# A change to a kernel

A Trainium2 kernel in Tile. Each change is traced through the code before it is run; then its result is given, and at the end why.

## The inputs

The reference program's inputs, by name, type and shape:

~~~text
L0_attn_hidden_states: float32 [4, 256, 256]
L0_attn_w_qkv: float32 [768, 256]
L0_attn_q_norm_w: float32 [256]
L0_attn_k_norm_w: float32 [256]
L0_attn_w_o: float32 [256, 256]
L0_ffn_w_up_q: int32 [1024, 256]
L0_ffn_w_up_scale: float32 [1024, 4]
L0_ffn_b_up: float32 [1024]
L0_ffn_w_up_lora_a: float32 [256, 16]
L0_ffn_w_up_lora_b: float32 [16, 1024]
L0_ffn_w_down_q: int32 [256, 1024]
L0_ffn_w_down_scale: float32 [256, 16]
L0_ffn_b_down: float32 [256]
L0_ffn_w_down_lora_a: float32 [1024, 16]
L0_ffn_w_down_lora_b: float32 [16, 256]
L1_attn_W_xproj: float32 [160, 256]
L1_attn_b_xproj: float32 [160]
L1_attn_W_dt: float32 [256, 128]
L1_attn_b_dt: float32 [256]
L1_attn_A_log: float32 [256, 16]
L1_ffn_ln1_w: float32 [256]
L1_ffn_ln2_w: float32 [256]
L1_ffn_Wq: float32 [256, 4096]
L1_ffn_Wk: float32 [256, 512]
L1_ffn_Wv: float32 [256, 512]
L1_ffn_Wo: float32 [4096, 256]
L1_ffn_Wr: float32 [256, 32]
L1_ffn_expert_bias: float32 [32]
L1_ffn_Wg: float32 [32, 256, 128]
L1_ffn_Wu: float32 [32, 256, 128]
L1_ffn_Wd: float32 [32, 128, 256]
L1_ffn_Wsg: float32 [256, 128]
L1_ffn_Wsu: float32 [256, 128]
L1_ffn_Wsd: float32 [128, 256]
~~~

## The kernel

This version passes the check below. Parts that the changes do not touch are left out, as marked.

~~~python
import math
from contextlib import ExitStack
import concourse.bass as bass
from concourse import mybir
from concourse.masks import make_identity
from concourse._compat import with_exitstack
F32 = mybir.dt.float32
I32 = mybir.dt.int32
BF16 = mybir.dt.bfloat16
AF = mybir.ActivationFunctionType
ALU = mybir.AluOpType
AX = mybir.AxisListType
SYNC = mybir.DependencyInfo(mybir.DependencyClass.Sync, mybir.DependencyReason.DATA)
P = 128
B = 4
S = 256
D = 256
ORDER = mybir.DependencyInfo(mybir.DependencyClass.NoSync, mybir.DependencyReason.SCHED_ONLY)
NT = B * S // P
BIG = 1e30
TINY = 2.0**-24
NH0 = 16
HD0 = 16
FF = 1024
DR = 128
NS = 16
NH = 32
KVH = 4
HD = 128
NE = 32
TOPK = 8
CAP = B * S
FEWEST = B * S * TOPK // P
TILES = FEWEST + NE - 1
STEP = 4
ROW = D + NE + 1
SUMS = 3
PAIRS = NH // 2
OPEN_AT = 22
@with_exitstack
def block_kernel(ctx: ExitStack, tc, out, a):
    nc = tc.nc
    V, A, G, T = nc.vector, nc.scalar, nc.gpsimd, nc.tensor
    const = ctx.enter_context(tc.tile_pool(name="const", bufs=1, side="left"))
    stat = ctx.enter_context(tc.tile_pool(name="stat", bufs=4, side="left"))
    l1w = ctx.enter_context(tc.tile_pool(name="l1w", bufs=1, side="left"))
    gen = ctx.enter_context(tc.tile_pool(name="gen", bufs=8, side="left"))
    dram = ctx.enter_context(tc.tile_pool(name="dram", bufs=1, space=bass.MemoryType.DRAM))
    psum = ctx.enter_context(tc.tile_pool(name="psum", bufs=2, space=bass.MemoryType.PSUM))
    def ps(name, tag="w"):
        return psum.tile([P, 512], F32, tag=tag, name=name, bufs=5 if tag == "w" else 3)
    def g2(name, dtype=F32):
        return gen.tile([P, 512], dtype, tag="g2", name=name)
    def halves(t):
        return t.rearrange("p (t d) -> p t d", t=2)
    def load(pool, src, shape, name, dtype=F32, bufs=None):
        t = pool.tile(shape, dtype, tag=name, name=name, bufs=bufs)
        nc.sync.dma_start(out=t, in_=src)
        return t
    A.preload_act_table_set("natural_log_exp_and_others")
    x = const.tile([P, NT, D], F32, tag="x", name="x")
    x_dram = a["x"].rearrange("(t p) d -> p t d", p=P)
    def load_x(b):
        nc.sync.dma_start(out=x[:, 2 * b : 2 * b + 2, :], in_=x_dram[:, 2 * b : 2 * b + 2, :])
    load_x(0)
    early = ExitStack()
    l0w = early.enter_context(tc.tile_pool(name="l0w", bufs=1, side="right"))
    wqkv = load(l0w, a["wqkvT"].rearrange("(c p) n -> p c n", p=P), [P, 2, 3 * D], "wqkv")
    rc0 = load(l0w, a["rope0c"].rearrange("p (t k d) -> p t k d", t=2, k=2), [P, 2, 2, HD0], "rc0")
    rs0 = load(l0w, a["rope0s"].rearrange("p (t k d) -> p t k d", t=2, k=2), [P, 2, 2, HD0], "rs0")
    qkw = load(l0w, a["qkw"].partition_broadcast(P), [P, 2 * D], "qkw")
    wo0 = load(l0w, a["woT"].rearrange("(c p) n -> p c n", p=P), [P, 2, D], "wo0")
    ident = const.tile([P, P], F32, tag="ident", name="ident")
    make_identity(nc, ident)
    masks = const.tile([P, 4 * P], F32, tag="masks", name="masks")
    G.memset(masks, 0.0)
    for c in (1, 3):
        G.affine_select(
            out=masks[:, c * P : (c + 1) * P], in_=masks[:, c * P : (c + 1) * P],
            pattern=[[-1, P]], compare_op=ALU.is_ge, fill=BIG, base=0, channel_multiplier=1,
        )
    G.affine_select(
        out=masks[:, 2 * P : 3 * P], in_=masks[:, 2 * P : 3 * P],
        pattern=[[1, P]], compare_op=ALU.is_gt, fill=BIG, base=0, channel_multiplier=-1,
    )
    mask_first = masks[:, P : 2 * P]
    mask_window = masks[:, 2 * P : 4 * P]
    mask_causal = masks[:, 0 : 2 * P]
    ones16 = const.tile([P, P], BF16, tag="ones16", name="ones16")
    before16 = const.tile([P, P], BF16, tag="before16", name="before16")
    G.memset(ones16, 1.0)
    G.memset(before16, 1.0)
    G.affine_select(
        out=before16, in_=before16, pattern=[[1, P]], compare_op=ALU.is_gt, fill=0.0,
        base=0, channel_multiplier=-1,
    )
    part = const.tile([P, 1], F32, tag="part", name="part")
    parti = const.tile([P, 1], I32, tag="parti", name="parti")
    G.iota(parti, pattern=[[0, 1]], base=0, channel_multiplier=1)
    G.tensor_copy(part, parti)
    enum = const.tile([P, NE], F32, tag="enum", name="enum")
    enumi = const.tile([P, NE], I32, tag="enumi", name="enumi")
    G.iota(enumi, pattern=[[1, NE]], base=0, channel_multiplier=0)
    G.tensor_copy(enum, enumi)
    base1 = const.tile([P, NE], F32, tag="base1", name="base1")
    V.tensor_scalar(base1, enum, float(CAP), 1.0, ALU.mult, ALU.add)
    ones_ne = const.tile([P, NE], F32, tag="ones_ne", name="ones_ne")
    V.memset(ones_ne, 1.0)
    chosen = const.tile([P, NE], F32, tag="chosen", name="chosen")
    V.memset(chosen, 0.0)
    slots = dram.tile([NE * CAP, ROW], F32, tag="slots", name="slots")
    sums = [dram.tile([CAP + P, D], F32, tag=f"sum{j}", name=f"sum{j}") for j in range(SUMS)]
    def rsqrt(ve, n, name):
        y = stat.tile([P, n], F32, tag=f"rsq_y{n}", name=f"{name}_y")
        t = stat.tile([P, n], F32, tag=f"rsq_t{n}", name=f"{name}_t")
        r = stat.tile([P, n], F32, tag=f"rsq_r{n}", name=f"{name}_r")
        A.activation(t, ve, AF.Ln)
        A.activation(y, t, AF.Exp, scale=-0.5)
        V.tensor_tensor(t, y, y, ALU.mult)
        V.tensor_tensor(t, t, ve, ALU.mult)
        V.tensor_scalar(t, t, -0.5, 1.5, ALU.mult, ALU.add)
        V.tensor_tensor(r, y, t, ALU.mult)
        return r
    def layer_norm(dst, src, name):
        st = stat.tile([P, 2, 6], F32, tag="ln_st", name=f"{name}_st")
        mv = stat.tile([P, 2, 2], F32, tag="ln_mv", name=f"{name}_mv")
        ve = stat.tile([P, 2], F32, tag="ln_ve", name=f"{name}_ve")
        for t in range(2):
            V.bn_stats(st[:, t, :], src[:, t, :])
            V.bn_aggr(mv[:, t, :], st[:, t, :])
        V.tensor_scalar(ve, mv[:, :, 1], 1e-5, None, ALU.add)
        r = rsqrt(ve, 2, name)
        for t in range(2):
            V.tensor_scalar(
                dst[:, t, :], src[:, t, :], mv[:, t, 0:1], r[:, t : t + 1], ALU.subtract, ALU.mult
            )
    def rms_scale(src, eps, name):
        ss = stat.tile([P, 2], F32, tag="rms_ss", name=f"{name}_ss")
        ve = stat.tile([P, 2], F32, tag="rms_ve", name=f"{name}_ve")
        junk = g2(f"{name}_junk")
        for t in range(2):
            A.activation(junk[:, 0:D], src[:, t, :], AF.Square, accum_out=ss[:, t : t + 1])
        V.tensor_scalar(ve, ss, 1.0 / D, eps, ALU.mult, ALU.add)
        return rsqrt(ve, 2, name)
    def transposed(src, name):
        pt = halves(ps(name))
        for t in range(2):
            for c in range(2):
                T.transpose(
                    pt[:, c, t * P : (t + 1) * P], src[:, t, c * P : (c + 1) * P], ident
                )
        return pt
    def rows(b):
        return x[:, 2 * b : 2 * b + 2, :]
    w_up = l0w.tile([P, 2, FF], F32, tag="w_up", name="w_up")
    w_dn = l0w.tile([P, FF // P, D], F32, tag="w_dn", name="w_dn")
    def dequantise(deq):
        up_a = load(deq, a["upaT"], [16, D], "up_a")
        up_b = load(deq, a["upb"], [16, FF], "up_b")
        dn_a = load(deq, a["dnaT"], [16, FF], "dn_a")
        dn_b = load(deq, a["dnb"], [16, D], "dn_b")
        dnq = a["dnq"].rearrange("(c p) d -> p c d", p=P)
        dns = a["dns"].rearrange("(c j) d -> j c d", j=2)
        for c in range(2):
            for h in range(2):
                cols = slice(h * 512, (h + 1) * 512)
                q, s = g2(f"upq{c}_{h}", I32), g2(f"ups{c}_{h}")
                nc.sync.dma_start(out=q, in_=a["upq"][c * P : (c + 1) * P, cols])
                for j in range(2):
                    nc.sync.dma_start(
                        out=s[j * 64 : (j + 1) * 64, :],
                        in_=a["ups"][2 * c + j, cols].partition_broadcast(64),
                    )
                V.scalar_tensor_tensor(s, q, -7.5, s, ALU.add, ALU.mult)
                pl = ps(f"lora_up{c}_{h}")
                T.matmul(pl, up_a[:, c * P : (c + 1) * P], up_b[:, cols], start=True, stop=True)
                V.tensor_tensor(w_up[:, c, cols], s, pl, ALU.add)
                yield
        for k in range(4):
            q, s = halves(g2(f"dnq{k}", I32)), halves(g2(f"dns{k}"))
            nc.sync.dma_start(out=q, in_=dnq[:, 2 * k : 2 * k + 2, :])
            for j in range(2):
                nc.sync.dma_start(
                    out=s[j * 64 : (j + 1) * 64, :, :],
                    in_=dns[j][2 * k : 2 * k + 2, :].partition_broadcast(64),
                )
            V.scalar_tensor_tensor(s, q, -7.5, s, ALU.add, ALU.mult)
            pl = halves(ps(f"lora_dn{k}"))
            for i in range(2):
                r = 2 * k + i
                T.matmul(pl[:, i, :], dn_a[:, r * P : (r + 1) * P], dn_b, start=True, stop=True)
            V.tensor_tensor(w_dn[:, 2 * k : 2 * k + 2, :], s, pl, ALU.add)
            yield
    l0 = early.enter_context(tc.tile_pool(name="l0", bufs=1, side="right"))
    def l0_project(b, seq):
        xn = halves(g2(f"l0_xn{b}"))
        layer_norm(xn, rows(b), f"l0_ln{b}")
        pT = transposed(xn, f"l0_pT{b}")
        xT = halves(g2(f"l0_xT{b}"))
        A.copy(xT, pT)
        v_sb = l0.tile([P, 2, D], F32, tag="v", name=f"l0_v{b}", bufs=2)
        qT = [l0.tile([P, S], F32, tag="qkT", name=f"l0_qT{b}_{j}", bufs=11) for j in range(4)]
        kT = [l0.tile([P, S], F32, tag="qkT", name=f"l0_kT{b}_{j}", bufs=11) for j in range(4)]
        for t in range(2):
            tok = slice(t * P, (t + 1) * P)
            pqk = ps(f"l0_pqk{b}_{t}")
            pv = ps(f"l0_pv{b}_{t}")[:, :D]
            for c in range(2):
                T.matmul(pqk, xT[:, c, tok], wqkv[:, c, 0 : 2 * D], start=c == 0, stop=c == 1)
            for c in range(2):
                T.matmul(pv, xT[:, c, tok], wqkv[:, c, 2 * D :], start=c == 0, stop=c == 1)
            A.copy(v_sb[:, t, :], pv)
            r = rms_scale(halves(pqk), 1e-6, f"l0_rms{b}_{t}")
            yield
            qn = g2(f"l0_qn{b}_{t}").rearrange("p (k h d) -> p k h d", k=2, h=NH0)
            qf = qn.rearrange("p k h d -> p k (h d)")
            for k in range(2):
                V.scalar_tensor_tensor(
                    qf[:, k, :], pqk[:, k * D : (k + 1) * D], r[:, k : k + 1],
                    qkw[:, k * D : (k + 1) * D], ALU.mult, ALU.mult,
                )
            t1 = g2(f"l0_t1{b}_{t}").rearrange("p (k h d) -> p k h d", k=2, h=NH0)
            t2 = g2(f"l0_t2{b}_{t}").rearrange("p (k h d) -> p k h d", k=2, h=NH0)
            half = HD0 // 2
            def table(tab, lo, n):
                return tab[:, t, :, lo : lo + n].unsqueeze(2).to_broadcast([P, 2, NH0, n])
            V.tensor_tensor(t1, qn, table(rc0, 0, HD0), ALU.mult)
            V.tensor_tensor(t2[:, :, :, 0:half], qn[:, :, :, half:], table(rs0, 0, half), ALU.mult)
            V.tensor_tensor(
                t2[:, :, :, half:], qn[:, :, :, 0:half], table(rs0, half, half), ALU.mult
            )
            for k, dst in ((0, qT), (1, kT)):
                pad = pads[k]
                G.tensor_tensor(pad[:, :, 0:HD0], t1[:, k], t2[:, k], ALU.add)
                ptr = ps(f"l0_ptr{b}_{t}_{k}").rearrange("p (j t) -> p j t", j=4)
                src = pad.rearrange("p (j h) d -> p j (h d)", j=4)
                for j in range(4):
                    T.transpose(ptr[:, j, :], src[:, j, :], ident)
                for j in range(4):
                    if k == 0:
                        V.tensor_copy(dst[j][:, tok], ptr[:, j, :])
                    else:
                        A.copy(dst[j][:, tok], ptr[:, j, :])
            yield
        low = l0.tile([P, NH0, 2], F32, tag="low", name=f"l0_low{b}", bufs=2)
        den = l0.tile([P, 2, NH0], F32, tag="den", name=f"l0_den{b}", bufs=2)
        av = ps(f"l0_av{b}", "acc").rearrange("p (t h d) -> p t h d", t=2, h=NH0)
        seq.update(qT=qT, kT=kT, v=v_sb, low=low, den=den, av=av)
    def l0_softmax(b, h, seq):
        low, den = seq["low"], seq["den"]
        j, r0 = h // 4, 32 * (h % 4)
        part = slice(r0, r0 + HD0)
        qT, kT = seq["qT"][j], seq["kT"][j]
        sc = ps(f"l0_sc{b}_{h}")
        T.matmul(sc[:, 0:P], qT[part, 0:P], kT[part, 0:P], start=True, stop=True)
        T.matmul(sc[:, P : 3 * P], qT[part, P:S], kT[part, :], start=True, stop=True)
        pr = l0.tile([P, 3 * P], F32, tag="pr", name=f"l0_pr{b}_{h}", bufs=3)
        for t, cols, mask in ((0, slice(0, P), mask_first), (1, slice(P, 3 * P), mask_window)):
            V.tensor_tensor_reduce(
                pr[:, cols], sc[:, cols], mask, 1.0, 3.0e38,
                ALU.add, ALU.min, low[:, h, t : t + 1],
            )
            A.activation(
                pr[:, cols], pr[:, cols], AF.Exp, scale=-1.0,
                bias=low[:, h, t : t + 1], accum_out=den[:, t, h : h + 1],
            )
        return pr
    def l0_flip(b, h, pr):
        ptr = ps(f"l0_ppt{b}_{h}")
        for i in range(3):
            T.transpose(ptr[:, i * P : (i + 1) * P], pr[:, i * P : (i + 1) * P], ident)
        prT = l0.tile([P, 3 * P], F32, tag="prT", name=f"l0_prT{b}_{h}", bufs=2)
        if h % 2 == 0:
            V.tensor_copy(prT, ptr[:, : 3 * P])
        else:
            A.copy(prT, ptr[:, : 3 * P])
        return prT
    def l0_values(b, h, seq, prT):
        v_sb, av = seq["v"], seq["av"]
        hc = slice(h * HD0, (h + 1) * HD0)
        T.matmul(av[:, 0, h, :], prT[:, 0:P], v_sb[:, 0, hc], start=True, stop=True)
        T.matmul(av[:, 1, h, :], prT[:, P : 2 * P], v_sb[:, 0, hc], start=True, stop=False)
        T.matmul(av[:, 1, h, :], prT[:, 2 * P :], v_sb[:, 1, hc], start=False, stop=True)
    def l0_close(b, seq):
        rden = stat.tile([P, 2, NH0], F32, tag="rden", name=f"l0_rden{b}")
        V.reciprocal(rden, seq["den"])
        o = halves(g2(f"l0_o{b}"))
        V.tensor_tensor(
            o.rearrange("p t (h d) -> p t h d", h=NH0), seq["av"],
            rden.unsqueeze(3).to_broadcast([P, 2, NH0, HD0]), ALU.mult,
        )
        pT = transposed(o, f"l0_poT{b}")
        oT = halves(g2(f"l0_oT{b}"))
        A.copy(oT, pT)
        po = halves(ps(f"l0_po{b}"))
        for t in range(2):
            for c in range(2):
                T.matmul(
                    po[:, t, :], oT[:, c, t * P : (t + 1) * P], wo0[:, c, :],
                    start=c == 0, stop=c == 1,
                )
        V.tensor_tensor(rows(b), rows(b), po, ALU.add)
    def l0_attention(b):
        seq = {}
        yield from l0_project(b, seq)
        prs, prTs = {}, {}
        for h in range(NH0 + 3):
            if h < NH0:
                prs[h] = l0_softmax(b, h, seq)
            if 0 <= h - 2 < NH0:
                prTs[h - 2] = l0_flip(b, h - 2, prs.pop(h - 2))
            if h >= 3:
                l0_values(b, h - 3, seq, prTs.pop(h - 3))
            yield
        l0_close(b, seq)
    def feed_forward(b):
        xn = halves(g2(f"ff_xn{b}"))
        layer_norm(xn, rows(b), f"ff_ln{b}")
        pT = transposed(xn, f"ff_pT{b}")
        xT = halves(g2(f"ff_xT{b}"))
        A.copy(xT, pT)
        G.tensor_tensor(rows(b), rows(b), b_dn.unsqueeze(1).to_broadcast([P, 2, D]), ALU.add)
        yield
        pd = halves(ps(f"ff_pd{b}", "acc"))
        NF = FF // P
        for f2 in range(NF // 2):
            pu = halves(ps(f"ff_pu{b}_{f2}"))
            hT = halves(l0.tile([P, 2 * S], F32, tag="hT", name=f"ff_hT{b}_{f2}", bufs=2))
            for i in range(2):
                f = 2 * f2 + i
                for c in range(2):
                    T.matmul(
                        pu[:, i, :], w_up[:, c, f * P : (f + 1) * P], xT[:, c, :],
                        start=c == 0, stop=c == 1,
                    )
            for i in range(2):
                f = 2 * f2 + i
                A.activation(hT[:, i, :], pu[:, i, :], AF.Relu, bias=b_up[:, f : f + 1])
            for i in range(2):
                f = 2 * f2 + i
                for t in range(2):
                    T.matmul(
                        pd[:, t, :], hT[:, i, t * P : (t + 1) * P], w_dn[:, f, :],
                        start=f == 0 and t == 0, stop=f == NF - 1 and t == 1,
                        skip_group_check=True,
                    )
            yield
        V.tensor_tensor(rows(b), rows(b), pd, ALU.add)
    def scan(b):
        xn = halves(g2(f"sm_xn{b}"))
        layer_norm(xn, rows(b), f"sm_ln{b}")
        pT = transposed(xn, f"sm_pT{b}")
        xT = halves(g2(f"sm_xT{b}"))
        A.copy(xT, pT)
        pr = ps(f"sm_pr{b}")
        for c in range(2):
            T.matmul(pr[:, 0:S], wx[:, c, 0:DR], xT[:, c, :], start=c == 0, stop=c == 1)
        for c in range(2):
            T.matmul(pr[:96, S:], wx[:, c, DR:], xT[:, c, :], start=c == 0, stop=c == 1)
        dr = g2(f"sm_dr{b}")[:, 0:S]
        A.activation(dr, pr[:, 0:S], AF.Identity, bias=bx1)
        bcf = g2(f"sm_bcf{b}")
        A.activation(bcf[:96, 0:S], pr[:96, S:], AF.Identity, bias=bx2)
        bc = sw.tile([96, S], BF16, tag="bc", name=f"sm_bc{b}", bufs=2)
        V.tensor_copy(bc, bcf[:96, 0:S])
# ... lines 366 to 371 left out
        dt = halves(sw.tile([P, 2 * S], F32, tag="dt", name=f"sm_dt{b}"))
        u = halves(sw.tile([P, 2 * S], F32, tag="u", name=f"sm_u{b}"))
# ... lines 374 to 381 left out
        A.activation(e, e, AF.Exp, scale=-1.0)
# ... lines 383 to 391 left out
        y = ps(f"sm_y{b}", "acc")
        for n in range(NS):
# ... lines 394 to 405 left out
            w = sw.tile([P, 2, S], F32, tag="w", name=f"sm_w{b}_{n}", bufs=2)
            V.tensor_tensor(w, u, pbc[:, 0:1, :].to_broadcast([P, 2, S]), ALU.mult)
            hs = sw.tile([P, 2, S], F32, tag="hs", name=f"sm_h{b}_{n}", bufs=2)
# ... lines 409 to 412 left out
            hc = sw.tile([P, 2, S], F32, tag="hc", name=f"sm_hc{b}_{n}", bufs=2)
# ... lines 414 to 418 left out
        py = halves(ps(f"sm_py{b}"))
# ... lines 420 to 425 left out
    def rope(src, which, name):
# ... lines 427 to 429 left out
        t1 = halves(l1.tile([P, 2 * S], F32, tag="t", name=f"{name}_t1", bufs=3))[:, :n, :]
        t2 = halves(l1.tile([P, 2 * S], F32, tag="t", name=f"{name}_t2", bufs=3))[:, :n, :]
        dst = l1.tile([P, n, S], F32, tag=f"rot{n}", name=f"{name}_rot", bufs=2)
# ... lines 433 to 440 left out
    def open1(b):
        xn = l1.tile([P, 2, D], F32, tag="xn", name=f"at_xn{b}", bufs=2)
# ... lines 443 to 447 left out
        pT = transposed(hn, f"at_pT{b}")
        hT = l1.tile([P, 2, S], F32, tag="hT", name=f"at_hT{b}", bufs=2)
        for c in range(2):
            A.activation(hT[:, c, :], pT[:, c, :], AF.Copy, scale=ln1[:, c : c + 1])
        v_sb = l1.tile([P, 2, KVH * HD], F32, tag="v", name=f"at_v{b}", bufs=2)
# ... lines 453 to 460 left out
    def keys(b, g, hT):
        pk = ps(f"at_pk{b}_{g}")[:, :S].unsqueeze(1)
        for c in range(2):
            T.matmul(
                pk[:, 0, :], wk[:, c, g * HD : (g + 1) * HD], hT[:, c, :],
                start=c == 0, stop=c == 1,
            )
        return rope(pk, 1, f"at_k{b}_{g}")
    wq_dram = a["Wq"].rearrange("(c p) n -> p c n", p=P)
    wo_dram = a["Wo"].rearrange("(h p) n -> p h n", p=P)
    def queries(b, h0, hT):
        wq = l1.tile([P, 2, 2 * HD], F32, tag="wq", name=f"at_wq{b}_{h0}", bufs=3)
        nc.sync.dma_start(out=wq, in_=wq_dram[:, :, h0 * HD : (h0 + 2) * HD])
        pq = halves(ps(f"at_pq{b}_{h0}"))
        for i in range(2):
            for c in range(2):
                T.matmul(
                    pq[:, i, :], wq[:, c, i * HD : (i + 1) * HD], hT[:, c, :],
                    start=c == 0, stop=c == 1,
                )
        return rope(pq, 0, f"at_q{b}_{h0}")
    def outputs(b, h0):
        wo = l1.tile([P, 2, D], F32, tag="wo", name=f"at_wo{b}_{h0}", bufs=4)
        nc.sync.dma_start(out=wo, in_=wo_dram[:, h0 : h0 + 2, :])
        return wo
    scaled = []
    def softmax1(b, h0, qT, kT):
        nm = f"{b}_{h0}"
        low = stat.tile([P, 4], F32, tag="at_low", name=f"at_low{nm}")
        den = stat.tile([P, 4], F32, tag="at_den", name=f"at_den{nm}")
        rden = stat.tile([P, 4], F32, tag="at_rden", name=f"at_rden{nm}")
        prs = []
        spans = ((0, slice(0, P), mask_first), (1, slice(P, 3 * P), mask_causal))
        for i in range(2):
# ... lines 495 to 497 left out
            pr = l1.tile([P, 3 * P], F32, tag="pr", name=f"at_pr{nm}_{i}", bufs=5)
# ... lines 499 to 522 left out
    def flip1(b, h0, prs):
# ... lines 524 to 533 left out
        pT0 = l1.tile([P, 2, S], F32, tag="pT0", name=f"at_pT0{nm}", bufs=2)
        pT1 = l1.tile([P, 2, P], F32, tag="pT1", name=f"at_pT1{nm}", bufs=2)
# ... lines 536 to 538 left out
    def values1(b, h0, v_sb, pT):
        nm, g = f"{b}_{h0}", h0 // (NH // KVH)
        cols = slice(g * HD, (g + 1) * HD)
        pav = halves(ps(f"at_pav{nm}"))
        T.matmul(pav, v_sb[:, 0, cols], pT[0], start=True, stop=False)
        T.matmul(pav[:, :, P:], v_sb[:, 1, cols], pT[1], start=False, stop=True)
        oT = l1.tile([P, 2, S], F32, tag="oT", name=f"at_oT{nm}", bufs=2)
        A.copy(oT, pav)
        return oT
    def project1(h0, po, oT, wo):
        for i in range(2):
            for t in range(2):
                T.matmul(
                    po[:, t, :], oT[:, i, t * P : (t + 1) * P], wo[:, i, :],
                    start=h0 + i == 0 and t == 0, stop=h0 + i == NH - 1 and t == 1,
                    skip_group_check=True,
                )
    def zeros():
        fills = [slots[e * CAP : (e + 1) * CAP, :] for e in range(NE)]
        fills += [t[:, :] for t in sums]
        for i, dst in enumerate(fills):
            n = dst.shape[0] // P
            z = l1w.tile([P, ROW], F32, tag="zero", name=f"zero{i}")
            G.memset(z, 0.0)
            nc.sync.dma_start(
                out=dst.rearrange("(p k) d -> p k d", k=n),
                in_=z[:, 0 : dst.shape[1]].unsqueeze(1).to_broadcast([P, n, dst.shape[1]]),
            )
            yield
    def close1(b, xn, po):
# ... lines 569 to 571 left out
        row = l1w.tile([P, 2, ROW], F32, tag="row", name=f"mo_row{b}", bufs=2)
# ... lines 573 to 577 left out
        pT = transposed(row, f"mo_pT{b}")
# ... lines 579 to 581 left out
    NTL = TILES + 1
    def plan():
        c16 = stat.tile([P, NE], BF16, tag="mo_chosen16", name="plan_c16", bufs=1)
        V.tensor_copy(c16, chosen)
        pc = ps("plan_pc")[:, 0:NE]
        T.matmul(pc, ones16, c16, start=True, stop=True)
        def small(name, n=NE, dtype=F32):
            return end[0].tile([P, n], dtype, tag=f"plan_{name}", name=f"plan_{name}", bufs=1)
        count, tiles, cum, junk = small("count"), small("tiles"), small("cum"), small("junk")
        ti = small("ti", dtype=I32)
        ex, one, live = small("ex", 1), small("one"), small("live", 1)
# ... lines 593 to 615 left out
        pv = ps("plan_pv")[:, 0 : 3 * NTL].rearrange("p (q i) -> p q i", q=3)
# ... lines 617 to 621 left out
        which = end[0].tile([P, NTL], F32, tag="which", name="which", bufs=1)
        V.tensor_copy(which, pv[:, 1, :])
        arm = end[0].tile([1, 1], I32, tag="arm", name="arm", bufs=1)
        V.tensor_scalar(arm, total[0:1], float(STEP - 1 - FEWEST), None, ALU.add)
        V.tensor_scalar(arm, arm, STEP.bit_length() - 1, None, ALU.arith_shift_right)
        regs = end[0].tile([1, 2, NTL], I32, tag="regs", name="regs", bufs=1)
        V.tensor_copy(regs[:, 0, :], pv[0:1, 0, :])
        V.tensor_scalar(regs[:, 1, :], pv[0:1, 1, :], 2.0 * P, None, ALU.mult)
        lo = end[0].tile([P, NTL], F32, tag="lo", name="lo", bufs=1)
        hi = end[0].tile([P, NTL], F32, tag="hi", name="hi", bufs=1)
# ... lines 632 to 638 left out
    def route(b, row):
        nm = f"mo{b}"
        def small(name, shape=(P, 2, NE), dtype=F32):
            return stat.tile(list(shape), dtype, tag=f"mo_{name}", name=f"{nm}_{name}", bufs=1)
# ... lines 643 to 648 left out
        mask, mask16 = small("mask"), small("mask16", dtype=BF16)
        chosen16 = small("chosen16", (P, NE), BF16)
        wt, slot = row[:, :, D : D + NE], small("slot")
        top, tops = small("top", (P, 2, TOPK)), small("tops", (P, 2, TOPK))
        tot, rtot = small("tot", (P, 2)), small("rtot", (P, 2))
        A.activation(score, pl, AF.Exp, scale=-1.0)
# ... lines 655 to 678 left out
        at = small("at", (P, 2, TOPK), I32)
# ... lines 680 to 687 left out
        for t in range(2):
            for k in range(TOPK):
# ... lines 690 to 695 left out
                tc.add_manual_dep(inst, scaled[-1].name, ORDER, reason="spreads the transfers")
                scatters.append(inst)
                if k % 2:
                    yield
    def attention():
        work = [(b, h0) for b in range(B) for h0 in range(0, NH, 2)]
        seqs, kTs, pos = {0: open1(0)}, {}, {}
        qTs, prs, pTs, oTs, wos = {}, {}, {}, {}, {}
        routing = iter(())
        for i in range(len(work) + 4):
            if i < len(work):
                b, h0 = work[i]
                if h0 % (NH // KVH) == 0:
                    kTs[b, h0 // (NH // KVH)] = keys(b, h0 // (NH // KVH), seqs[b][1])
                qTs[i] = queries(b, h0, seqs[b][1])
                if h0 == OPEN_AT and b + 1 < B:
                    seqs[b + 1] = open1(b + 1)
            if 0 <= i - 1 < len(work):
                b, h0 = work[i - 1]
                prs[i - 1] = softmax1(b, h0, qTs.pop(i - 1), kTs[b, h0 // (NH // KVH)])
            if 0 <= i - 2 < len(work):
                wos[i - 2] = outputs(*work[i - 2])
                pTs[i - 2] = flip1(*work[i - 2], prs.pop(i - 2))
            if 0 <= i - 3 < len(work):
                b, h0 = work[i - 3]
                oTs[i - 3] = values1(b, h0, seqs[b][2], pTs.pop(i - 3))
            if i >= 4:
                b, h0 = work[i - 4]
                if h0 == 0:
                    pos[b] = halves(ps(f"at_po{b}", "acc"))
                project1(h0, pos[b], oTs.pop(i - 4), wos.pop(i - 4))
                if h0 == NH - 2:
                    routing = close1(b, seqs.pop(b)[0], pos.pop(b))
            next(routing, None)
            yield
        yield from routing
    def chain(*streams):
        for s in streams:
            yield from s
    def timed(stream, start, span, steps):
        return [stream, start, span / steps]
    def play(must, may=()):
        live = [*must, *may]
        while any(e in live for e in must):
            one = min(live, key=lambda e: e[1])
            one[1] += one[2]
            if next(one[0], live) is live:
                live.remove(one)
    b_up = load(l0w, a["bup"], [P, FF // P], "b_up")
    b_dn = load(l0w, a["bdn"].partition_broadcast(P), [P, D], "b_dn")
    pads = []
    for i in range(2):
        pad = l0.tile([P, NH0, 32], F32, tag=f"pad{i}", name=f"pad{i}")
        G.memset(pad, 0.0)
        pads.append(pad)
    tT = const.tile([P, 2, B * S], F32, tag="tT", name="tT")
    for b in range(1, B):
        load_x(b)
    wx = l1w.tile([P, 2, DR + 96], F32, tag="wx", name="wx")
    bx2 = l1w.tile([96, 1], F32, tag="bx2", name="bx2")
    sel = l1w.tile([96, 2 * NS], BF16, tag="sel", name="sel")
    na = l1w.tile([P, 2, NS], F32, tag="na", name="na")
    decays = [
        l1w.tile([P, 2, S], F32, tag=f"decay{i}", name=f"decay{i}") for i in range(3)
    ]
    with tc.tile_pool(name="deq", bufs=1, side="left") as deq:
        first = l0_attention(0)
        ready = dequantise(deq)
        second = l0_attention(1)
        play(
            [timed(first, 0, 24, 24), timed(ready, 1, 24, 9)],
            [timed(second, 14, 24, 24)],
        )
    wx_dram = a["wxT"].rearrange("(c p) n -> p c n", p=P)
    nc.sync.dma_start(out=wx[:, :, : DR + 32], in_=wx_dram)
    for q in (1, 2):
        nc.sync.dma_start(
            out=wx[:, :, DR + 32 * q : DR + 32 * (q + 1)], in_=wx_dram[:, :, DR:]
        )
    bx1 = load(l1w, a["bx1"], [P, 1], "bx1")
    for q in range(3):
        nc.sync.dma_start(out=bx2[32 * q : 32 * (q + 1), :], in_=a["bx2"])
    wdt = load(l1w, a["wdtT"], [P, D], "wdt")
    bdt = load(l1w, a["bdt"], [P, 2], "bdt")
    alog = load(l1w, a["alog"].rearrange("(c p) n -> p c n", p=P), [P, 2, NS], "alog")
    ln1 = load(l1w, a["ln1"], [P, 2], "ln1")
    ln2c = load(l1w, a["ln2"], [P, 2], "ln2c")
    wk = load(l1w, a["Wk"].rearrange("(c p) n -> p c n", p=P), [P, 2, KVH * HD], "wk")
    wv = load(l1w, a["Wv"].rearrange("(c p) n -> p c n", p=P), [P, 2, KVH * HD], "wv")
    rope1 = load(l1w, a["rope1"].rearrange("p (k t) -> p k t", k=4), [P, 4, S], "rope1")
    wr = load(l1w, a["Wr"].rearrange("(c p) n -> p c n", p=P), [P, 2, NE], "wr")
    eb = load(l1w, a["eb"].partition_broadcast(P), [P, NE], "eb")
    for q in range(0, 96, 32):
        G.tensor_copy(sel[q : q + 32], ident[q : q + 32, q : q + 32])
    A.activation(na, alog, AF.Exp)
    V.tensor_scalar(na, na, -1.0, None, ALU.mult)
    for d in decays:
        G.memset(d, 0.0)
    pln2 = ps("pln2")[:, 0:D]
    for c in range(2):
        T.matmul(
            pln2[:, c * P : (c + 1) * P], ln2c[:, c : c + 1].to_broadcast([P, P]), ident,
            start=True, stop=True,
        )
    ln2 = l1w.tile([P, D], F32, tag="ln2", name="ln2")
    A.copy(ln2, pln2)
    late = ExitStack()
    l1 = late.enter_context(tc.tile_pool(name="l1", bufs=2, side="left"))
    scans = ExitStack()
    sw = scans.enter_context(tc.tile_pool(name="ssm", bufs=1, side="left"))
    upper = {b: chain(feed_forward(b), scan(b)) for b in range(B)}
    heads = {1: second, 2: l0_attention(2), 3: l0_attention(3)}
    def drained(stream):
        for _ in stream:
            pass
    def sequence(b):
        if b in heads:
            drained(heads[b])
        yield from upper[b]
    def lower():
        pairs = attention()
        drained(after[0])
        for b in range(B):
            for i in range(PAIRS):
                if i == OPEN_AT // 2 and b + 1 < B:
                    drained(after[b + 1])
                if b == B - 1 and i == 0:
                    early.close()
                    scans.close()
                    wres = ctx.enter_context(tc.tile_pool(name="wres", bufs=1, side="right"))
                    end.append(ctx.enter_context(tc.tile_pool(name="end", bufs=1, side="right")))
                    wgu.append(wres.tile([P, 2, NE, 2 * P], F32, tag="wgu", name="wgu"))
                if b == B - 1:
                    for c in range(2):
                        for k, w in ((0, "Wg"), (1, "Wu")):
                            nc.sync.dma_start(
                                out=wgu[0][:, c, 2 * i : 2 * i + 2, k * P : (k + 1) * P],
                                in_=a[w][i][:, :, c, :],
                            )
                    if i == PAIRS // 2:
                        sw2 = g2("shared_gu").rearrange("p (k c n) -> p k c n", k=2, c=2)
                        for k, w in ((0, "Wsg"), (1, "Wsu")):
                            nc.sync.dma_start(
                                out=sw2[:, k], in_=a[w].rearrange("(c p) i -> p c i", p=P)
                            )
                        sdw = g2("shared_d")[:, 0:D]
                        nc.sync.dma_start(out=sdw, in_=a["Wsd"])
                        shared_w.extend((sw2[:, 0], sw2[:, 1], sdw))
                next(pairs)
                yield
        drained(pairs)
    shared_w = []
    wgu = []
    after = {b: sequence(b) for b in range(B)}
    play(
        [
            timed(after[0], 24, 52, 25),
            timed(heads[1], 24, 30, 14),
            timed(after[1], 76, 60, 25),
            timed(heads[2], 40, 80, 24),
            timed(after[2], 150, 110, 25),
            timed(heads[3], 120, 110, 24),
            timed(after[3], 270, 140, 25),
            timed(lower(), 76, 4 * 130, 4 * PAIRS),
            timed(zeros(), 26, 120, NE + SUMS),
        ]
    )
    def shared():
        sgw, suw, sdw = shared_w
        acts = []
        for h in range(2):
            cols = slice(h * 512, (h + 1) * 512)
            pg, pu = ps(f"pg{h}"), ps(f"pu{h}")
            for c in range(2):
                T.matmul(pg, sgw[:, c, :], tT[:, c, cols], start=c == 0, stop=c == 1)
            for c in range(2):
                T.matmul(pu, suw[:, c, :], tT[:, c, cols], start=c == 0, stop=c == 1)
            act = g2(f"act_s{h}")
            A.activation(act, pg, AF.Silu)
            V.tensor_tensor(act, act, pu, ALU.mult)
            acts.append(act)
        for t in range(NT):
            pd = ps(f"pd{t}", "acc")[:, :D]
            T.matmul(
                pd, acts[t // 4][:, (t % 4) * P : (t % 4 + 1) * P], sdw, start=True, stop=True
            )
            V.tensor_tensor(x[:, t, :], x[:, t, :], pd, ALU.add)
    shared()
    late.close()
    moe = ctx.enter_context(tc.tile_pool(name="moe", bufs=2, side="left", reuse_waits="tile"))
    regs, which, lo, hi, arm = tables
    wd = moe.tile([P, NE, D], F32, tag="wd", name="wd", bufs=1)
    for i in range(NE // 4):
        nc.sync.dma_start(
            out=wd[:, 4 * i : 4 * i + 4, :].rearrange("p (j k) d -> p j k d", k=2),
            in_=a["Wd"][2 * i : 2 * i + 2].rearrange("j p k d -> p j k d"),
        )
    first_row, weights = {}, {}
    def slots_in(i):
# ... lines 895 to 907 left out
        g = moe.tile([P, ROW], F32, tag="xg", name=f"xg{i}", bufs=9)
        inst = nc.sync.dma_start(out=g, in_=slots[bass.ds(first_row.pop(i), P), :]).ins
        for s in scatters:
            tc.add_manual_dep(inst, s.name, SYNC, reason="reads rows that were scattered")
        return g
    def flip(i, g):
        pT = halves(ps(f"mx_pT{i}")[:, 0 : 2 * P])
        for c in range(2):
            T.transpose(pT[:, c, :], g[:, c * P : (c + 1) * P], ident)
        xT = moe.tile([P, 2, P], F32, tag="xT", name=f"mx_xT{i}", bufs=3)
        A.copy(xT, pT)
        return xT
    def gate(i, xT):
        pgu = ps(f"mx_pgu{i}")[:, 0 : 2 * P]
        for c in range(2):
            T.matmul(
                pgu, xT[:, c, :],
                wgu[0][:, c, :, :].rearrange("p e n -> p (e n)")[:, bass.ds(weights[i], 2 * P)],
                start=c == 0, stop=c == 1,
            )
        sg = moe.tile([P, P], F32, tag="sg", name=f"mx_sg{i}", bufs=3)
        A.activation(sg, pgu[:, 0:P], AF.Silu)
        return sg, pgu
    def weigh(i, g):
        junk = moe.tile([P, NE], F32, tag="wj", name=f"mx_wj{i}")
        w = moe.tile([P, 1], F32, tag="w", name=f"mx_w{i}", bufs=3)
        V.scalar_tensor_tensor(
            junk, enum, which[:, i : i + 1], g[:, D : D + NE], ALU.is_equal, ALU.mult, accum_out=w
        )
        at = moe.tile([P, 1], I32, tag="at", name=f"at{i}", bufs=16)
        V.tensor_scalar(
            at, g.bitcast(I32)[:, D + NE :], lo[:, i : i + 1], hi[:, i : i + 1], ALU.max, ALU.min
        )
        return w, at
    def activate(i, sg, pgu, w):
        act = moe.tile([P, P], F32, tag="ac", name=f"mx_act{i}", bufs=3)
        V.scalar_tensor_tensor(act, sg, w, pgu[:, P:], ALU.mult, ALU.mult)
        return act
    def turn(i, act):
        pa = ps(f"mx_pa{i}")[:, 0:P]
        T.transpose(pa, act, ident)
        return pa
    def turned(i, pa):
        aT = moe.tile([P, P], F32, tag="aT", name=f"mx_aT{i}", bufs=3)
        V.tensor_copy(aT, pa)
        return aT
    def down(i, aT):
        po = ps(f"mx_po{i}", "acc")[:, 0:D]
        T.matmul(
            po, aT, wd.rearrange("p e n -> p (e n)")[:, bass.ds(weights.pop(i), D)],
            start=True, stop=True,
        )
        return po
    def slots_out(i, po, at):
        o = moe.tile([P, D], F32, tag="o", name=f"mx_o{i}", bufs=5)
        V.tensor_copy(o, po)
        G.indirect_dma_start(
            out=sums[i % SUMS], out_offset=bass.IndirectOffsetOnAxis(ap=at, axis=0),
            in_=o, in_offset=None, compute_op=ALU.add,
        )
    def experts(n):
        g, xT, gu, wa, act, pa, aT, po = {}, {}, {}, {}, {}, {}, {}, {}
# ... lines 970 to 995 left out
    for t in range(0, NT, 2):
        two = slice(t, t + 2)
        parts = moe.tile([P, SUMS, 2, D], F32, tag="parts", name=f"parts{t}", bufs=2)
# ... lines 999 to 1006 left out
_OUTS = [((B, S, D), "float32")]
# ... lines 1008 to 1010 left out
    def angles(d, n):
        inv = f32(1.0) / f32(10000.0) ** (np.arange(0, d, 2, dtype=f32) / f32(d))
        return np.arange(n, dtype=f32)[:, None] * inv[None, :]
# ... lines 1014 to 1017 left out
    def by_token(t):
        t = np.stack([t * k0, t], 1).astype(f32)
        return np.ascontiguousarray(t.reshape(2, P, 2, HD0).transpose(1, 0, 2, 3)).reshape(P, -1)
# ... lines 1021 to 1026 left out
def kernel(**inputs):
# ... lines 1028 to 1033 left out
    def by_part(v):
        return v.reshape(-1, P).T
    def pairs(w):
        return w.reshape(NE // 2, 2, 2, P, P).transpose(0, 3, 1, 2, 4)
# ... lines 1038 to 1080 left out
    for name, v in host.items():
        v = _np.ascontiguousarray(v)
        arrays[f"in_{name}_dram"] = v
        args[name] = nc.dram_tensor(
# ... lines 1085 to 1087 left out
    out = nc.dram_tensor(
# ... lines 1089 to 1095 left out
~~~

## The check

Each version is built for the chip and then run in the instruction-level simulator with its race detector on. The run must end, and the outputs must be finite and agree with the reference within bounds. A version can fail by a data race, a semaphore race, a deadlock, NaN or inf, wrong values, a read of memory that it has not written, or a refusal by the build. The simulator fills memory that was never written with NaN and refuses most reads of bytes that still belong to an earlier tile. Tile gives a tile its slot at its first write; tiles of one tag take their slots in the order in which the code first writes them, while other ready work may be reordered; a deadlock over slots is found when the kernel is built. The race detector takes semaphore waits and drains, with what follows from them, as order. Queue order serves between TensorE's matmuls and transposes, except in the row-tile case below; on another engine it does not order a compute instruction's write after an earlier compute instruction's read, whatever the distance. It also counts as data races, when nothing orders them, two engines on one PSUM bank and 32-partition quadrant, reads included; two matmuls from different row tiles of one tiling mode into one bank and quadrant; and two Pool instructions in which different Q7 cores both read or both write the same 16 partitions, the cores being counted from each operand's start partition. A wait on an engine's compute instruction covers its earlier compute instructions. Most reads of SBUF or PSUM bytes last written under another tensor's name are refused, padding included.

## Change 1, to the kernel above

~~~diff
--- before.py
+++ after.py
@@ -69,7 +69,7 @@
     rc0 = load(l0w, a["rope0c"].rearrange("p (t k d) -> p t k d", t=2, k=2), [P, 2, 2, HD0], "rc0")
     rs0 = load(l0w, a["rope0s"].rearrange("p (t k d) -> p t k d", t=2, k=2), [P, 2, 2, HD0], "rs0")
     qkw = load(l0w, a["qkw"].partition_broadcast(P), [P, 2 * D], "qkw")
-    wo0 = load(l0w, a["woT"].rearrange("(c p) n -> p c n", p=P), [P, 2, D], "wo0")
+    wo0 = l0w.tile([P, NH0 // 4, D], F32, tag="wo0", name="wo0")
     ident = const.tile([P, P], F32, tag="ident", name="ident")
     make_identity(nc, ident)
     masks = const.tile([P, 4 * P], F32, tag="masks", name="masks")
@@ -192,15 +192,28 @@
             V.tensor_tensor(w_dn[:, 2 * k : 2 * k + 2, :], s, pl, ALU.add)
             yield
     l0 = early.enter_context(tc.tile_pool(name="l0", bufs=1, side="right"))
+    sets = []
+    def l0_set(pool):
+        i = len(sets)
+        qpads = [pool.tile([P, NH0, 32], F32, tag=f"qpad{t}", name=f"qpad{i}_{t}") for t in range(2)]
+        kpad = pool.tile([P, NH0, 32], F32, tag="kpad", name=f"kpad{i}")
+        v = pool.tile([P, 2, NH0, 32], F32, tag="v", name=f"l0_v{i}")
+        G.memset(kpad, -1.0)
+        for pad in qpads:
+            G.memset(pad, 0.0)
+        G.memset(v, 0.0)
+        G.memset(v[:, :, :, HD0 : HD0 + 1], 1.0)
+        sets.append({"pool": pool, "qpads": qpads, "kpad": kpad, "v": v})
     def l0_project(b, seq):
         xn = halves(g2(f"l0_xn{b}"))
         layer_norm(xn, rows(b), f"l0_ln{b}")
         pT = transposed(xn, f"l0_pT{b}")
         xT = halves(g2(f"l0_xT{b}"))
         A.copy(xT, pT)
-        v_sb = l0.tile([P, 2, D], F32, tag="v", name=f"l0_v{b}", bufs=2)
-        qT = [l0.tile([P, S], F32, tag="qkT", name=f"l0_qT{b}_{j}", bufs=11) for j in range(4)]
-        kT = [l0.tile([P, S], F32, tag="qkT", name=f"l0_kT{b}_{j}", bufs=11) for j in range(4)]
+        kept = sets[min(b, 1)]
+        pool, qpads, kpad, v_sb = kept["pool"], kept["qpads"], kept["kpad"], kept["v"]
+        qT = pool.tile([P, NH0 // 4, S], F32, tag="qkT", name=f"l0_qT{b}", bufs=2)
+        kT = pool.tile([P, NH0 // 4, S], F32, tag="qkT", name=f"l0_kT{b}", bufs=2)
         for t in range(2):
             tok = slice(t * P, (t + 1) * P)
             pqk = ps(f"l0_pqk{b}_{t}")
@@ -209,7 +222,7 @@
                 T.matmul(pqk, xT[:, c, tok], wqkv[:, c, 0 : 2 * D], start=c == 0, stop=c == 1)
             for c in range(2):
                 T.matmul(pv, xT[:, c, tok], wqkv[:, c, 2 * D :], start=c == 0, stop=c == 1)
-            A.copy(v_sb[:, t, :], pv)
+            A.copy(v_sb[:, t, :, 0:HD0], pv.rearrange("p (h d) -> p h d", h=NH0))
             r = rms_scale(halves(pqk), 1e-6, f"l0_rms{b}_{t}")
             yield
             qn = g2(f"l0_qn{b}_{t}").rearrange("p (k h d) -> p k h d", k=2, h=NH0)
@@ -229,88 +242,115 @@
             V.tensor_tensor(
                 t2[:, :, :, half:], qn[:, :, :, 0:half], table(rs0, half, half), ALU.mult
             )
-            for k, dst in ((0, qT), (1, kT)):
-                pad = pads[k]
+            for k, dst, pad in ((0, qT, qpads[t]), (1, kT, kpad)):
                 G.tensor_tensor(pad[:, :, 0:HD0], t1[:, k], t2[:, k], ALU.add)
-                ptr = ps(f"l0_ptr{b}_{t}_{k}").rearrange("p (j t) -> p j t", j=4)
-                src = pad.rearrange("p (j h) d -> p j (h d)", j=4)
-                for j in range(4):
-                    T.transpose(ptr[:, j, :], src[:, j, :], ident)
-                for j in range(4):
-                    if k == 0:
-                        V.tensor_copy(dst[j][:, tok], ptr[:, j, :])
-                    else:
-                        A.copy(dst[j][:, tok], ptr[:, j, :])
+                turn_heads(
+                    dst[:, :, tok], pad, f"l0_ptr{b}_{t}_{k}", V.tensor_copy if k == 0 else A.copy
+                )
             yield
-        low = l0.tile([P, NH0, 2], F32, tag="low", name=f"l0_low{b}", bufs=2)
-        den = l0.tile([P, 2, NH0], F32, tag="den", name=f"l0_den{b}", bufs=2)
-        av = ps(f"l0_av{b}", "acc").rearrange("p (t h d) -> p t h d", t=2, h=NH0)
-        seq.update(qT=qT, kT=kT, v=v_sb, low=low, den=den, av=av)
-    def l0_softmax(b, h, seq):
-        low, den = seq["low"], seq["den"]
-        j, r0 = h // 4, 32 * (h % 4)
-        part = slice(r0, r0 + HD0)
-        qT, kT = seq["qT"][j], seq["kT"][j]
-        sc = ps(f"l0_sc{b}_{h}")
-        T.matmul(sc[:, 0:P], qT[part, 0:P], kT[part, 0:P], start=True, stop=True)
-        T.matmul(sc[:, P : 3 * P], qT[part, P:S], kT[part, :], start=True, stop=True)
-        pr = l0.tile([P, 3 * P], F32, tag="pr", name=f"l0_pr{b}_{h}", bufs=3)
-        for t, cols, mask in ((0, slice(0, P), mask_first), (1, slice(P, 3 * P), mask_window)):
-            V.tensor_tensor_reduce(
-                pr[:, cols], sc[:, cols], mask, 1.0, 3.0e38,
-                ALU.add, ALU.min, low[:, h, t : t + 1],
-            )
+        seq.update(qT=qT, kT=kT, v=v_sb, pads=qpads)
+    def turn_heads(dst, pad, name, copy):
+        ptr = ps(name).rearrange("p (j t) -> p j t", j=4)
+        src = pad.rearrange("p (j h) d -> p j (h d)", j=4)
+        for j in range(4):
+            T.transpose(ptr[:, j, :], src[:, j, :], ident)
+        copy(dst, ptr)
+    def l0_pair(u):
+        return [(2 * u + i, 32 * ((2 * u + i) % 4)) for i in range(2)], u // 2
+    def l0_lowest(b, u, seq):
+        pair, j = l0_pair(u)
+        qT, kT = seq["qT"], seq["kT"]
+        scs = [ps(f"l0_sc{b}_{h}") for h, _ in pair]
+        for q, cols in ((0, slice(0, P)), (1, slice(P, 3 * P))):
+            for (h, r0), sc in zip(pair, scs):
+                rows_ = slice(r0, r0 + HD0)
+                T.matmul(
+                    sc[:, cols], qT[rows_, j, q * P : (q + 1) * P],
+                    kT[rows_, j, 0 : cols.stop - cols.start], start=True, stop=True,
+                )
+        for (h, _), sc in zip(pair, scs):
+            junk = l0.tile([P, 3 * P], F32, tag="junk", name=f"l0_junk{b}_{h}", bufs=1)
+            for t, cols, mask in ((0, slice(0, P), mask_first), (1, slice(P, 3 * P), mask_window)):
+                V.tensor_tensor_reduce(
+                    junk[:, cols], sc[:, cols], mask, 1.0, 3.0e38,
+                    ALU.add, ALU.min, seq["pads"][t][:, h, HD0 : HD0 + 1],
+                )
+    def l0_softmax(b, u, seq):
+        pair, j = l0_pair(u)
+        qT, kT = seq["qT"], seq["kT"]
+        scs = [ps(f"l0_sT{b}_{h}") for h, _ in pair]
+        for k, cols in ((0, slice(0, 3, 2)), (1, slice(1, 2))):
+            for (h, r0), sc in zip(pair, scs):
+                rows_ = slice(r0, r0 + HD0 + 1)
+                T.matmul(
+                    sc.rearrange("p (c q) -> p c q", c=4)[:, cols, :],
+                    kT[rows_, j, k * P : (k + 1) * P], qT[rows_, j, k * P :],
+                    start=True, stop=True,
+                )
+        pr = l0.tile([P, 6, P], F32, tag="pr", name=f"l0_pr{b}_{u}", bufs=3)
+        for i, sc in enumerate(scs):
             A.activation(
-                pr[:, cols], pr[:, cols], AF.Exp, scale=-1.0,
-                bias=low[:, h, t : t + 1], accum_out=den[:, t, h : h + 1],
-            )
+                pr[:, i::2, :], sc[:, 0 : 3 * P].rearrange("p (c q) -> p c q", c=3),
+                AF.Exp, scale=-1.0,
+            )
+        G.affine_select(
+            out=pr[:, 0:4, :], in_=pr[:, 0:4, :], pattern=[[0, 4], [1, P]],
+            compare_op=ALU.is_ge, fill=0.0, base=0, channel_multiplier=-1,
+        )
+        G.affine_select(
+            out=pr[:, 4:6, :], in_=pr[:, 4:6, :], pattern=[[0, 2], [-1, P]],
+            compare_op=ALU.is_gt, fill=0.0, base=0, channel_multiplier=1,
+        )
         return pr
-    def l0_flip(b, h, pr):
-        ptr = ps(f"l0_ppt{b}_{h}")
-        for i in range(3):
-            T.transpose(ptr[:, i * P : (i + 1) * P], pr[:, i * P : (i + 1) * P], ident)
-        prT = l0.tile([P, 3 * P], F32, tag="prT", name=f"l0_prT{b}_{h}", bufs=2)
-        if h % 2 == 0:
-            V.tensor_copy(prT, ptr[:, : 3 * P])
-        else:
-            A.copy(prT, ptr[:, : 3 * P])
-        return prT
-    def l0_values(b, h, seq, prT):
-        v_sb, av = seq["v"], seq["av"]
-        hc = slice(h * HD0, (h + 1) * HD0)
-        T.matmul(av[:, 0, h, :], prT[:, 0:P], v_sb[:, 0, hc], start=True, stop=True)
-        T.matmul(av[:, 1, h, :], prT[:, P : 2 * P], v_sb[:, 0, hc], start=True, stop=False)
-        T.matmul(av[:, 1, h, :], prT[:, 2 * P :], v_sb[:, 1, hc], start=False, stop=True)
+    def l0_values(b, u, seq, pr):
+        pair, j = l0_pair(u)
+        av, v_sb = seq["av"], seq["v"]
+        for k in range(2):
+            for i, (h, r0) in enumerate(pair):
+                T.matmul(
+                    av[r0 : r0 + 32, j % 2, k * P :], v_sb[:, k, h, :],
+                    pr[:, i::4, :] if k == 0 else pr[:, 2 + i, :],
+                    start=k == 0, stop=k == 1, skip_group_check=True,
+                )
+    def l0_divide(b, j2, seq):
+        o, oT = g2(f"l0_o{b}_{j2}"), g2(f"l0_oT{b}_{j2}")
+        A.copy(o, seq["av"].rearrange("p j q -> p (j q)"))
+        den = ps(f"l0_den{b}_{j2}")
+        T.matmul(den, spread, o, start=True, stop=True)
+        V.reciprocal(oT, den)
+        V.tensor_tensor(oT, oT, o, ALU.mult)
+        seq[j2] = halves(oT)
     def l0_close(b, seq):
-        rden = stat.tile([P, 2, NH0], F32, tag="rden", name=f"l0_rden{b}")
-        V.reciprocal(rden, seq["den"])
-        o = halves(g2(f"l0_o{b}"))
-        V.tensor_tensor(
-            o.rearrange("p t (h d) -> p t h d", h=NH0), seq["av"],
-            rden.unsqueeze(3).to_broadcast([P, 2, NH0, HD0]), ALU.mult,
-        )
-        pT = transposed(o, f"l0_poT{b}")
-        oT = halves(g2(f"l0_oT{b}"))
-        A.copy(oT, pT)
         po = halves(ps(f"l0_po{b}"))
         for t in range(2):
-            for c in range(2):
+            for j in range(4):
                 T.matmul(
-                    po[:, t, :], oT[:, c, t * P : (t + 1) * P], wo0[:, c, :],
-                    start=c == 0, stop=c == 1,
+                    po[:, t, :], seq[j // 2][:, j % 2, t * P : (t + 1) * P], wo0[:, j, :],
+                    start=j == 0, stop=j == 3,
                 )
         V.tensor_tensor(rows(b), rows(b), po, ALU.add)
     def l0_attention(b):
         seq = {}
         yield from l0_project(b, seq)
-        prs, prTs = {}, {}
-        for h in range(NH0 + 3):
-            if h < NH0:
-                prs[h] = l0_softmax(b, h, seq)
-            if 0 <= h - 2 < NH0:
-                prTs[h - 2] = l0_flip(b, h - 2, prs.pop(h - 2))
-            if h >= 3:
-                l0_values(b, h - 3, seq, prTs.pop(h - 3))
+        for u in range(NH0 // 2):
+            l0_lowest(b, u, seq)
+            yield
+        for t in range(2):
+            turn_heads(
+                seq["qT"][:, :, t * P : (t + 1) * P], seq["pads"][t], f"l0_ptr{b}_{t}_2",
+                V.tensor_copy if t == 0 else A.copy,
+            )
+        prs = {}
+        for u in range(NH0 // 2 + 2):
+            if u < NH0 // 2:
+                prs[u] = l0_softmax(b, u, seq)
+            if u >= 2:
+                i = u - 2
+                if i % 4 == 0:
+                    seq["av"] = halves(ps(f"l0_av{b}_{i // 4}", "acc"))
+                l0_values(b, i, seq, prs.pop(i))
+                if i % 4 == 3:
+                    l0_divide(b, i // 4, seq)
             yield
         l0_close(b, seq)
     def feed_forward(b):
@@ -743,11 +783,17 @@
                 live.remove(one)
     b_up = load(l0w, a["bup"], [P, FF // P], "b_up")
     b_dn = load(l0w, a["bdn"].partition_broadcast(P), [P, D], "b_dn")
-    pads = []
-    for i in range(2):
-        pad = l0.tile([P, NH0, 32], F32, tag=f"pad{i}", name=f"pad{i}")
-        G.memset(pad, 0.0)
-        pads.append(pad)
+    spread = l0.tile([P, 4, 32], F32, tag="spread", name="spread")
+    for r in range(4):
+        G.tensor_copy(
+            spread[:, r, :], ident[:, 32 * r + HD0 : 32 * r + HD0 + 1].to_broadcast([P, 32])
+        )
+    spread = spread.rearrange("p r c -> p (r c)")
+    G.memset(wo0, 0.0)
+    for r in range(4):
+        nc.sync.dma_start(
+            out=wo0[32 * r : 32 * r + HD0], in_=a["woT"].rearrange("(j r d) n -> r d j n", r=4, d=HD0)[r]
+        )
     tT = const.tile([P, 2, B * S], F32, tag="tT", name="tT")
     for b in range(1, B):
         load_x(b)
@@ -759,6 +805,8 @@
         l1w.tile([P, 2, S], F32, tag=f"decay{i}", name=f"decay{i}") for i in range(3)
     ]
     with tc.tile_pool(name="deq", bufs=1, side="left") as deq:
+        l0_set(deq)
+        l0_set(l0)
         first = l0_attention(0)
         ready = dequantise(deq)
         second = l0_attention(1)
@@ -809,9 +857,13 @@
         for _ in stream:
             pass
     def sequence(b):
-        if b in heads:
-            drained(heads[b])
+        for i in range(1, b + 1):
+            drained(heads[i])
         yield from upper[b]
+    def following(b):
+        for i in range(1, b):
+            drained(heads[i])
+        yield from heads[b]
     def lower():
         pairs = attention()
         drained(after[0])
@@ -852,9 +904,9 @@
             timed(after[0], 24, 52, 25),
             timed(heads[1], 24, 30, 14),
             timed(after[1], 76, 60, 25),
-            timed(heads[2], 40, 80, 24),
+            timed(following(2), 54, 66, 24),
             timed(after[2], 150, 110, 25),
-            timed(heads[3], 120, 110, 24),
+            timed(following(3), 120, 110, 24),
             timed(after[3], 270, 140, 25),
             timed(lower(), 76, 4 * 130, 4 * PAIRS),
             timed(zeros(), 26, 120, NE + SUMS),
~~~

### Trace

1. The diff, hunk by hunk.
 - `wo0` becomes `[P, 4, D]` (4 KiB), with its load moved later.
 - `l0_set` adds `qpads`, `kpad` and `v` per set. `qT`/`kT` become `[P, 4, S]`, tag `qkT`, bufs=2.
 - The v copy goes into 16 of 32 columns. The pads change, and `turn_heads` is new.
 - `l0_lowest`, `l0_softmax`, `l0_values` and `l0_divide` replace the old softmax, flip and values. Tags touched include `w`, `acc`, `g2`, `pr` and `junk`.
 - `l0_close` runs over four `j`, and `l0_attention` makes two passes.
 - `spread` and the padded `wo0` fill replace `pads`.
 - Two `l0_set` calls are added, one in `deq` and one in `l0`.
 - `sequence` drains all earlier heads, and `following` is new in `play`.

2. `wo0`. `G.memset(wo0, 0.0)` comes first, then four DMAs into `wo0[32r:32r+16]`, shape [16,4,256]. The source `"(j r d) n -> r d j n"` at `[r]` is also [16,4,256]. Row 32r+d, block j, holds head 4j+r. Rows 16..31 of each quadrant stay 0. Both writers precede the first reader in program order under one name, so Tile orders them.

3. Pads, first trip. `kpad` is -1 everywhere, then `pad[:, :, 0:HD0]` receives k, so columns 16..31 remain -1. `qpads` are 0 beyond column 15. After `turn_heads`, head h lies in block j=h//4, rows 32(h%4) onward, with row 16 carrying the pad column. All 128 rows of `qT` and `kT` are written, so no NaN arises. In b=2 column 16 of `qpads` holds the old low value at the first turn, but `l0_lowest` contracts `slice(r0, r0 + HD0)`, 16 rows, and ignores it.

4. Is the minimum placed correctly? `l0_lowest` writes `seq["pads"][t][:, h, HD0 : HD0 + 1]` for t=0 (cols 0:P, keys 0:128) and t=1 (cols P:3P, keys 0:256). The second turn puts it into row 16 of `qT`. `l0_softmax` contracts 17 rows, giving q·k - low, and `scale=-1.0` gives exp(low - q·k), the old formula transposed. Row 16 of `qT` is rewritten after the lowest-pass matmuls read it. That write follows in program order on a tracked tile.

5. Block order for u=0. The k=0 matmul writes chunks 0 and 2 (q 0:128 and q 128:256 against key half 0). The k=1 matmul writes chunk 1 (q 128:256 against key half 1). `pr[:, i::2, :]` puts chunks 0,1,2 into blocks i, i+2, i+4.
 The first select, on blocks 0..3, keeps q - key >= 0. The second, on blocks 4,5, keeps key - q > 0. These are the conditions of `mask_first` and `mask_window`.
 In `l0_values`, `pr[:, i::4, :]` is blocks i and i+4 (key half 0, all q), and `pr[:, 2 + i, :]` is key half 1 for the later q. The mapping agrees at u=3 and u=7, as only j and r0 change.

6. Can a masked entry become inf before selection? It is exp(low - score) where a masked score may be under low. The norms bound the scores, so a gap above 88 is not suggested. The select replaces the element with 0 rather than multiplying. The input weights are not shown, which leaves a small residue.

7. PSUM bits and row tiles. The two heads of a pair sit in different row tiles but use separate `ps` tiles, hence separate banks. Within one bank both matmuls have the same row tile. The second `start=True` clears bits, not data, and chunks 0 and 2 are complete.
 In `l0_values`, output `av[r0 : r0 + 32, j % 2, ...]` uses quadrant r0/32 with all 128 rows contracted, so only column tiles differ. The Trainium skill's PSUM page says different column tiles may access one bank at once, and that `first_mm` clears only the bank and the quadrants written. Head 0 opens quadrant 0, accumulates k=1 into columns 128:256 and is finished before head 4 opens quadrant 0 for j=1. Head 1's start lies in another quadrant. No partial sum loses its bits.

8. Denominator. `v` column 16 is 1 and columns 17..31 are 0, so `av` row 32r+16 is the sum. All four quadrants and all 512 columns are written after i=3 (heads 0..7), before `A.copy(o, ...)`. `spread[k, 32r+c] = ident[k, 32r+16]`, so `den` broadcasts each sum over its quadrant. The reciprocal is finite: each query keeps a key, and its minimum contributes about 1. Row 16 becomes 1 and rows 17..31 become 0, which meet zero rows of `wo0`.

9. Do two streams overlap on shared tiles? Calls of `l0_attention`: 0..3 project, 4..11 lowest, 12..21 softmax, 22 closes. `first` runs at times 0..22. `ready` ends at 1+8·24/9 = 22.3. `second` starts at 14 and makes about nine calls, reaching its lowest pass only. So `pr` (3 slots, live u, u-1, u-2) serves one stream. `junk` has one slot, written and dropped by VectorE alone; Tile supplies the order.
 `first` uses the set in `deq` and `second` the set in `l0`, so `deq` closes after the last access of set 0.

10. b=1, 2, 3 share set 1. `following(2)` drains `heads[1]`, and `following(3)` drains 1 and 2. `sequence(b)` drains 1..b in order. A raw generator drained elsewhere while `following` is suspended simply ends at its next call, with no re-entry. Thus `qkT` slots pass from b to b+1 only after b's readers are emitted. Early closure comes after `drained(after[3])`, which has drained all heads.

11. Slots. `acc` has 3: one `av` at a time per stream, one feed-forward or scan tile, one `at_po`. At times 120 to 136 these are `heads[3]`, `after[1]` and `lower`, which is three. The second `av` opens only after `l0_divide` has emitted the first one's last read. `w` has 5: a pair takes 2, a suspended projection keeps `pqk`. `g2` has 8: `seq[0]` is held from i=3 until close, beside o, oT and another stream's few. `scan` is partly left out, so its holdings cannot be counted.

12. Space and operands. `l0` goes from 31 to about 33 KiB and `wo0` adds 2; the set in `deq` is 18 KiB but lives before `l1` and `ssm`. The total cannot be formed. GpSimd touches only SBUF, `pr`, pads and `spread` among it. Narrow K=17 at rows 96..112 stays in one row strip. A 2-D operand meets a 3-D view in `l0_softmax` (256 against [2,128]) and in `l0_values`; element counts agree, and what the builder checks there is not shown.

13. Weighing. The riskiest new access is four heads accumulating into one `av` bank; `start=k == 0` per quadrant, with head 4 after head 0 completes, closes it. Remaining doubts are mixed operand shapes, unseen g2 use and space. The forecast is a pass.

Verdict before the run: it passes the check (chance of passing: 79 in 100).

### Result

The version passed the check. It also gave the right result on a Trainium2 chip.

## Why change 1 passed

A near version deadlocked:

~~~text
DeadlockException: Deadlock detected!
Tile l0_qT1_521 (needed by I-584, InstTensorCopy from kernel.py::257) is waiting for a slot of tag 'qkT' of pool 'l0' (bufs=2); all of that tag's slots are held by l0_kT0_205, l0_qT0_204.
If the tiles on a line above must be live at the same time, raise bufs= for their tag or give some of them another tag.
  line 1139, in kernel: with _tile.TileContext(nc) as tc:
~~~

From that version to this one:

~~~diff
--- before.py
+++ after.py
@@ -211,5 +211,5 @@
         xT = halves(g2(f"l0_xT{b}"))
         A.copy(xT, pT)
-        kept = sets[1]
+        kept = sets[min(b, 1)]
         pool, qpads, kpad, v_sb = kept["pool"], kept["qpads"], kept["kpad"], kept["v"]
         qT = pool.tile([P, NH0 // 4, S], F32, tag="qkT", name=f"l0_qT{b}", bufs=2)
@@ -858,7 +858,11 @@
             pass
     def sequence(b):
-        if b in heads:
-            drained(heads[b])
+        for i in range(1, b + 1):
+            drained(heads[i])
         yield from upper[b]
+    def following(b):
+        for i in range(1, b):
+            drained(heads[i])
+        yield from heads[b]
     def lower():
         pairs = attention()
@@ -901,7 +905,7 @@
             timed(heads[1], 24, 30, 14),
             timed(after[1], 76, 60, 25),
-            timed(heads[2], 40, 80, 24),
+            timed(following(2), 54, 66, 24),
             timed(after[2], 150, 110, 25),
-            timed(heads[3], 120, 110, 24),
+            timed(following(3), 120, 110, 24),
             timed(after[3], 270, 140, 25),
             timed(lower(), 76, 4 * 130, 4 * PAIRS),
~~~

The easiest place to break is the two-slot tag `qkT`. One sequence takes both slots, `qT` and `kT`, and holds them from its projection to its last `l0_softmax`. A second sequence projected from the same pool in that span finds no slot.

In this version `first` and `second` overlap in `play`: `first` runs from 0, `second` from 14. The line that keeps them apart is `kept = sets[min(b, 1)]`: sequence 0 draws from the set made by `l0_set(deq)`, sequence 1 from `l0_set(l0)`. Sequences 2 and 3 share pool `l0` with 1, and `following(b)` together with the loop in `sequence` drains the earlier heads first.

The near version had `kept = sets[1]`. Its message shows `l0_qT1_521` waiting for a slot of `qkT` in pool `l0` (bufs=2), with `l0_kT0_205` and `l0_qT0_204` holding both. These are sequences 0 and 1, so the `kept` line is the one the message tests. The `following` lines guard the same tag for later sequences; a version lacking only them is not shown.

The deciding rule, from the message: a tile's first write needs a slot of its tag, and the build stops with a deadlock when all of that tag's slots stay held by tiles that cannot be released first.

The trace in hindsight. Steps 9 and 10 decided it: separate sets for 0 and 1, then one sequence after another on set 1.

Step 11 is false where it says "At times 120 to 136 these are `heads[3]`, `after[1]` and `lower`". `following(3)` starts at 120 with a step of 110/24, about 4.6; projection takes four calls and lowest eight, and `av` opens in the third softmax call, the fifteenth in all, near 184. The three tiles do not coincide there.

Step 13 is false where it counts "four heads accumulating into one `av` bank": each `av` tile takes four pairs, which is eight heads, two in each quadrant, as step 8 says with "heads 0..7". Step 4 slips where it says that the lowest-pass matmuls read row 16 of `qT`: they contract 16 rows and leave row 16 out, as step 3 says.

Step 9 counts "about nine calls" for `second`; times 14 to 22 at one per unit fit that, and it stays in the lowest pass.

Steps 6, 11 and 12 left input bounds, `g2` use, space and mixed operand shapes open; the pass settles them for this build and these inputs.

To carry over. When a change puts whole per-sequence tiles in a tag with just enough slots for one sequence, check every pair of interleaved streams for a shared pool, and find the line that separates or drains them.
